# A change to a kernel

A Trainium2 kernel in raw Bass. Each change is traced through the code before it is run; then its result is given, and at the end why.

## The inputs

From the reference program:

~~~python
kernel_name = 'mk_decoder_preln_d1_seqx_r4_3ad1a2'
~~~

The reference program's inputs, by name, type and shape:

~~~text
x: float32 [4, 1024, 256]
ctx_1024: float32 [4, 77, 256]
mask_BxSxS2_ik1: int32 [4, 1024, 77]
L0_attn_Wq: float32 [256, 256]
L0_attn_bq: float32 [256]
L0_attn_Wk: float32 [256, 64]
L0_attn_bk: float32 [64]
L0_attn_Wv: float32 [256, 64]
L0_attn_bv: float32 [64]
L0_attn_Wo: float32 [256, 256]
L0_attn_bo: float32 [256]
L0_xattn_Wq: float32 [16, 256, 64]
L0_xattn_Wk: float32 [16, 256, 64]
L0_xattn_Wv: float32 [16, 256, 64]
L0_xattn_Wo: float32 [1024, 256]
L0_ffn_ln_scale: float32 [256]
L0_ffn_ln_bias: float32 [256]
L0_ffn_gate_w: float32 [8, 256]
L0_ffn_Wg: float32 [8, 256, 512]
L0_ffn_Wu: float32 [8, 256, 512]
L0_ffn_Wd: float32 [8, 512, 256]
L0_ffn_sWg: float32 [256, 512]
L0_ffn_sWu: float32 [256, 512]
L0_ffn_sWd: float32 [512, 256]
~~~

## The kernel

This version passes the check below. Parts that the changes do not touch are left out, as marked.

~~~python
import math
import concourse.bass as bass
from concourse import mybir
from contextlib import ExitStack
F32 = mybir.dt.float32
F32R = mybir.dt.float32r
BF16 = mybir.dt.bfloat16
I32 = mybir.dt.int32
U32 = mybir.dt.uint32
ALU = mybir.AluOpType
ACT = mybir.ActivationFunctionType
AX = mybir.AxisListType
P = 128
D = 256
KD = D // P
B = 4
S = 1024
TB = S // P
# ... lines 19 to 23 left out
NKV = 4
GH = NH // NKV
HD = D // NH
NG = B * NKV
SCALE = HD ** -0.5
NE = 8
# ... lines 30 to 33 left out
VW = 32
# ... lines 35 to 37 left out
HALF = 512
# ... lines 39 to 49 left out
def staggered(eng, n, lags, step):
    depth = max(lags) + 1
    low = depth + 1 + (depth + 1) % 2
# ... lines 53 to 68 left out
        for part, at_row in ((0, 0), (1, HD), (0, 2 * HD)):
# ... lines 70 to 72 left out
def phase_qkv(nc, T):
    X, ident, VA, q_parts, k_parts = T["X"], T["ident"], T["VA"], T["q_parts"], T["k_parts"]
    with ExitStack() as ctx:
        def sb(name, shape, dt=F32):
            return ctx.enter_context(nc.sbuf_tensor(name, shape, dt))
        def sem(name):
            return ctx.enter_context(nc.semaphore(name))
        wq = sb("wq_sb", [P, KD, D])
        wk = sb("wk_sb", [P, KD, NKV * HD])
        wv = sb("wv_sb", [P, KD, NKV * HD])
# ... lines 83 to 91 left out
        part = sb("part", [P, 2, 2, 3, HALF], F32R)
        psT = ctx.enter_context(nc.psum_tensor("psT", [P, 2, HALF], F32))
        psQ = ctx.enter_context(nc.psum_tensor("psQ", [P, 3, HALF], F32))
        psV = ctx.enter_context(nc.psum_tensor("psV", [P, 2, HALF], F32))
# ... lines 96 to 110 left out
        v_done = sem("v_done")
# ... lines 112 to 119 left out
        def _(sp):
# ... lines 121 to 126 left out
            for i in range(NQ):
                e, b = i % 2, i // (S // HALF)
                tokens = slice(i % (S // HALF) * HALF, (i % (S // HALF) + 1) * HALF)
                for m, rows in MS:
                    sp.wait_ge(low_done, i * NM + m + 1)
                    if m < 2:
                        to = q_parts.rearrange("b j g h d n -> b j (g h d) n")[b, :, m * P:(m + 1) * P, tokens]
                    else:
                        to = k_parts.rearrange("b j g d n -> b j (g d) n")[b, :, :, tokens]
# ... lines 136 to 143 left out
        def _(pool):
# ... lines 145 to 165 left out
        def _(dve):
            def step(quad):
# ... lines 168 to 181 left out
                if t := quad(2):
# ... lines 183 to 186 left out
                    for m, rows in MS:
                        dve.wait_ge(high_done, at(i, NM, m + 1))
                        dve.scalar_tensor_tensor(part[0:rows, e, 1, m, :], psQ[0:rows, m, :], bqk[0:rows, m:m + 1],
                                                 part.bitcast(F32)[0:rows, e, 0, m, :], ALU.add, ALU.subtract).then_inc(low_done, 1)
# ... lines 191 to 201 left out
                if t := quad(2):
                    i, e = t
                    dve.wait_ge(v_done, at(i, 1, 1))
# ... lines 205 to 211 left out
        def _(act):
            act.dma_start(wq[:, :, :], T["Wq"].rearrange("(k p) n -> p k n", p=P)).then_inc(w_loaded, 16)
            act.dma_start(wk[:, :, :], T["Wk"].rearrange("(k p) n -> p k n", p=P)).then_inc(w_loaded, 16)
            act.dma_start(wv[:, :, :], T["Wv"].rearrange("(k p) n -> p k n", p=P)).then_inc(w_loaded, 16)
# ... lines 216 to 218 left out
            def step(quad):
                def turned(q):
                    if t := quad(1):
                        i, e = t
                        act.wait_ge(tr_done, at(i, QUAD, q + 1))
                        if q == 0 and not peeled(i, 2):
                            act.wait_ge(v_done, at(i, 1, -1))
                        act.activation(xnT[:, e, :, q * P:(q + 1) * P],
                                       psT[:, q % 2, 0:KD * P].rearrange("p (k n) -> p k n", k=KD), ACT.Copy).then_inc(xnT_done, 1)
                def part1(m, rows):
                    if t := quad(2):
# ... lines 230 to 233 left out
                        act.activation(part[0:rows, e, 0, m, :], psQ[0:rows, m, :], ACT.Identity,
                                       bias=bqk[0:rows, m:m + 1]).then_inc(high_done, 1)
# ... lines 236 to 244 left out
        def _(pe):
            def step(quad):
# ... lines 247 to 255 left out
                def project(m, rows):
                    if t := quad(2):
                        i, e = t
                        if m == 0:
                            pe.wait_ge(xnT_done, at(i, QUAD, QUAD))
                        if not peeled(i, 1):
                            pe.wait_ge(low_done, at(i, NM, m + 1 - NM))
                        for k in range(KD):
                            w = wk[:, k, :] if m == 2 else wq[:, k, m * P:(m + 1) * P]
                            mm = pe.matmul(psQ[0:rows, m, :], w, xnT[:, e, k, :], start=(k == 0), stop=(k == KD - 1))
                        mm.then_inc(proj_done, 1)
# ... lines 267 to 273 left out
                if t := quad(2):
# ... lines 275 to 281 left out
                    mm.then_inc(v_done, 1)
# ... lines 283 to 285 left out
def phase_attention(nc, T):
    VA, OU, QS, KS, m_parts = T["VA"], T["OU"], T["QS"], T["KS"], T["m_parts"]
    loaded = T["loaded"]
    with ExitStack() as ctx:
        def sb(name, shape, dt=F32):
            return ctx.enter_context(nc.sbuf_tensor(name, shape, dt))
        def sem(name):
            return ctx.enter_context(nc.semaphore(name))
# ... lines 294 to 332 left out
        def _(sp):
# ... lines 334 to 337 left out
            def rows(i, slot, half):
                sp.wait_ge(mt_done, 2 * i + half + 1)
                sp.dma_start(m_parts[i, half, :].rearrange("(u k n) -> k u n", k=4, n=32), max_parts_t[:, :]).then_inc(m_stored, 16)
                sp.wait_ge(m_stored, 16 * (2 * i + half + 1))
                for r in range(2):
                    sp.dma_start(QS.bitcast(F32)[r * ROWS + KQ:r * ROWS + KM, slot, :, half * HALF:(half + 1) * HALF],
                                 m_parts[i, half, :].rearrange("(j a r n) -> r j a n", j=2, r=2, n=HALF)[r]).then_inc(rows_set[half], 16)
# ... lines 345 to 349 left out
            for half in range(2):
                sp.wait_ge(rows_set[half], NROWS * NG)
        @block.gpsimd
        def _(pool):
            pool.memset(zero[:, :, :], 0.0).then_inc(zero_set, 1)
            pool.wait_ge(zero_set, 1)
            for rows in (T["xf_rows"], T["acc"]):
                pool.dma_start(rows[NT * P:, :], zero[:, 0, :]).then_inc(spare_cleared, 16)
            def values(i, e):
                if not (isinstance(i, int) and i < 2):
                    pool.wait_ge(pv_done, count(i, NC, -NC))
                    pool.sem_inc(T["waited_pool"], 1)
                pool.tensor_copy(VG[:, e, :, :], VA[:, i, :, :]).then_inc(v_copied, 1)
            def maxima(g):
# ... lines 364 to 370 left out
                pool.tensor_tensor(max_parts[:, 1, :], neg_max[:, :], max_parts[:, 0, :], ALU.subtract).then_inc(m2_done, 1)
# ... lines 372 to 378 left out
        def _(dve):
# ... lines 380 to 384 left out
            def maxima(i, slot, half):
# ... lines 386 to 396 left out
                dve.wait_ge(max_taken, count(i, 2 * NU, 2 * NC * (half + 1)))
# ... lines 398 to 405 left out
        def _(act):
            def take_out(i, half):
                act.wait_ge(pv_done, count(i, NC, TB * (half + 1)))
                act.activation(OU[:, :, :].rearrange("p g (b n) -> p (g b) n", b=B)[:, i, half * HALF:(half + 1) * HALF], psO[:, 0, :],
                               ACT.Copy).then_inc(out_copied, 1)
# ... lines 411 to 426 left out
        def _(pe):
            def pass_a(i, slot, v, r):
# ... lines 429 to 432 left out
                pe.matmul(psA[:, bank_of(slot, m), :], QS[top:top + KQ, slot, h // 2, t * P:(t + 1) * P],
                          KS[top:top + KQ, slot, n * HALF:(n + 1) * HALF], start=True, stop=True).then_inc(a_done, 1)
            def pass_b(i, slot, u, r, first):
                k, a = divmod(u, 2)
                half, c = divmod(k, TB)
# ... lines 438 to 444 left out
            def times_values(i, e, w):
                k, q = divmod(w, 2)
                half, c = divmod(k, TB)
                cols = slice(q * HALF // 2, (q + 1) * HALF // 2)
                if q == 0:
                    pe.wait_ge(exp_done, count(i, NU, 2 * k + 2))
                if c == 0 and q == 0:
                    if half == 0:
                        pe.wait_ge(v_copied, count(i, 1, 1))
                    if half or not (isinstance(i, int) and i < 1):
                        pe.wait_ge(out_copied, count(i, 2, half))
                for h in range(GH):
                    mm = pe.matmul(psO[h * VW:(h + 1) * VW, 0, cols], VG[:, e, c, :], PT[:, k % 4, h, cols],
                                   start=(c == 0 and q == 0), stop=(c == TB - 1 and q == 1))
                if q == 1:
                    mm.then_inc(pv_done, 1)
            def group(i, slot):
                e = slot % 2
                for u in range(NU):
# ... lines 464 to 475 left out
                    elif i:
# ... lines 477 to 481 left out
            for i in range(NG):
                group(i, i % SLOTS)
            for u in range(NU, NU + LAG):
                times_values(NG - 1, 1, u - LAG)
EARLY_TILES = 24
XH = 16
XD = 64
SC = 77
# ... lines 490 to 495 stand in the diff
NEG_RAW = NEG / XSCALE
def phase_self_out(nc, T):
    X, OU, ident = T["X"], T["OU"], T["ident"]
    with ExitStack() as ctx:
        def sb(name, shape, dt=F32):
            return ctx.enter_context(nc.sbuf_tensor(name, shape, dt))
        def sem(name):
            return ctx.enter_context(nc.semaphore(name))
        wo = sb("wo_sb", [P, KD, D])
        bo = sb("bo_sb", [P, D])
        OT = sb("OT", [P, 2, NKV, P])
# ... lines 507 to 512 stand in the diff
        w_in = sem("so_w_in")
        bias_added = sem("so_bias_added")
        sums_in = [sem("so_sums_in_even"), sem("so_sums_in_odd")]
        rows_done = sem("so_rows_done")
        recip_done = sem("so_recip_done")
        norm_done = sem("so_norm_done")
        turned = sem("so_turned")
        turned_in = sem("so_turned_in")
# ... lines 521 to 524 left out
        def _(sp):
            sp.dma_start(wo[:, :, :], T["Wo"].rearrange("(k p) n -> p k n", p=P)).then_inc(w_in, 16)
            sp.dma_start(bo[:, :], T["bo"].rearrange("(a n) -> a n", a=1).to_broadcast([P, D])).then_inc(w_in, 16)
# ... lines 528 to 539 left out
        def _(pool):
            pool.wait_ge(w_in, 32)
# ... lines 542 to 545 left out
        def _(pe):
            pe.wait_ge(w_in, 32)
            def step(tile):
                if t := tile(2):
                    i, e = t
                    pe.wait_ge(turned_in, at(i, 1, 1))
# ... lines 552 to 556 left out
                if t := tile(1):
                    i, e = t
                    pe.wait_ge(norm_done, at(i, 1, 1))
                    if not peeled(i, 2):
                        pe.wait_ge(turned_in, at(i, 1, -1))
                    for k in range(KD):
                        mm = pe.transpose(psU[:, e, k * P:(k + 1) * P], ON[:, e, k * P:(k + 1) * P], ident[:, :])
                    mm.then_inc(turned, 1)
                if t := tile(0):
# ... lines 566 to 569 left out
                    for g in range(NKV):
                        mm = pe.transpose(psR[:, e, g * P:(g + 1) * P], OT[:, e, g, :], ident[:, :])
# ... lines 572 to 574 left out
        def _(dve):
            def step(tile):
                if t := tile(0):
                    i, e = t
                    rows = psR[:, e, :].rearrange("p (h r) -> p h r", r=VW)
                    dve.wait_ge(rows_done, at(i, 1, 1))
                    if not peeled(i, 2):
                        dve.wait_ge(norm_done, at(i, 1, -1))
                        dve.wait_ge(turned, at(i, 1, -1))
                    dve.reciprocal(recip[:, e, :], rows[:, :, HD]).then_inc(recip_done, 1)
                    dve.wait_ge(recip_done, at(i, 1, 1))
                    dve.tensor_tensor(ON[:, e, :].rearrange("p (h d) -> p h d", d=HD), rows[:, :, 0:HD],
# ... lines 587 to 590 left out
                    dve.wait_ge(y_done, at(i, 1, 1))
                    dve.wait_ge(bias_added, at(i, 1, 1))
                    dve.tensor_tensor(X[:, i, :], psY[:, e, 0:D], X[:, i, :], ALU.add).then_inc(x_added, 1)
            staggered(dve, NT, (0, 1, 2), step)
        @block.scalar
        def _(act):
            def copy(i, e):
                act.wait_ge(turned, at(i, 1, 1))
# ... lines 599 to 786 stand in the diff
    with ExitStack() as ctx:
        def sb(name, shape, dt=F32):
            return ctx.enter_context(nc.sbuf_tensor(name, shape, dt))
        def sem(name):
            return ctx.enter_context(nc.semaphore(name))
        mask = sb("mask_sb", [P, 2, SC], I32)
        stats = sb("x_stats", [P, 2, 6])
        mean_var = sb("x_mean_var", [P, 2, 2])
# ... lines 795 to 798 left out
        xnT = [sb(f"x_xnT{part}", [P, 2, KD, P], F32R) for part in range(2)]
        SX = sb("x_scores", [P, 2, XH * SC])
        PX = sb("x_probs", [P, 2, NPK * P])
        row_max = sb("x_row_max", [P, 2, XH])
        neg_max = sb("x_neg_max", [P, 2, XH])
        row_sum = sb("x_row_sum", [P, 2, XH])
        recip = sb("x_recip", [P, XH])
        ET = sb("x_ET", [P, NPK, P])
# ... lines 807 to 814 left out
        psS = ctx.enter_context(nc.psum_tensor("psS", [P, 3, HALF], F32))
        psE = ctx.enter_context(nc.psum_tensor("psE", [P, 3, HALF], F32))
        psX = ctx.enter_context(nc.psum_tensor("psX", [P, 1, HALF], F32))
        psY = ctx.enter_context(nc.psum_tensor("psYx", [P, 1, HALF], F32))
        L_LN, L_XT, L_S, L_SM, L_E, L_Y, L_XF, L_XR, L_RT, L_LM, L_LG = LAGS = range(11)
        EARLY = 6
        RX, LX = slice(D, 2 * D), slice(D, D + NE)
# ... lines 822 to 824 left out
        w_in = sem("n_w_in")
# ... lines 826 to 850 left out
        def by_head(A, e):
            return A[:, e, 0:XH * SC].rearrange("p (h n) -> p h n", n=SC)
        def over_keys(ap):
            return ap.rearrange("p (h a) -> p h a", a=1).to_broadcast([P, XH, SC])
        @block.sync
        def _(sp):
            sp.dma_start(gate[:, :, :], T["gateT"].rearrange("(k p) n -> p k n", p=P)).then_inc(w_in, 16)
            sp.dma_start(affine[:, :, :], T["affine"]).then_inc(w_in, 16)
            mk = T["mask"].rearrange("b (t p) n -> (b t) p n", p=P)
            for n, (w, raw) in enumerate(zip(("sWg", "sWu", "sWd"), T["shared_raw"])):
                sp.dma_start(raw[:, :, :], T[w].rearrange("(k p) n -> p k n", p=P)).then_inc(shared_in, 16)
            def load(i):
                if i >= 2:
                    sp.wait_ge(s_in, 3 * (i - 2) + 3)
                sp.dma_start(mask[:, i % 2, :], mk[i, :, :]).then_inc(mask_in[i % 2], 16)
# ... lines 866 to 872 stand in the diff
                sp.dma_start(T["acc"][i * P:(i + 1) * P, :], X[:, i, :]).then_inc(kept, 16)
            for i in range(NT + L_XF):
                if i < NT:
                    load(i)
                for b in (2, 3):
                    if i == (b - 1) * TB + 3:
                        load_products(b)
                if i >= L_XF:
                    keep(i - L_XF)
            sp.wait_ge(mx_in, 32 * B)
# ... lines 883 to 886 left out
        def _(pool):
            pool.memset(neg_half[:, :], -0.5).then_inc(const, 1)
            pool.wait_ge(const, 1)
            pool.memset(PX[:, :, XH * SC:NPK * P], 0.0).then_inc(const, 1)
            pool.wait_ge(const, 2)
            def step(tile):
                if t := tile(L_S):
                    i, e = t
                    if not peeled(i, 2):
                        pool.wait_ge(exp_done, at(i, XH, -XH))
# ... lines 897 to 904 left out
                if (t := tile(L_E)) and isinstance(t[0], int) and t[0] < len(T["shared_split"]):
                    n = t[0]
                    high, low = T["shared_split"][n]
                    pool.wait_ge(shared_high, n + 1)
                    pool.tensor_tensor(low[:, :, :], T["shared_raw"][n][:, :, :], high[:, :, :], ALU.subtract).then_inc(shared_low, 1)
# ... lines 910 to 918 left out
        def _(pe):
            def step(tile):
                def scores(banks):
                    if t := tile(L_S):
                        i, e = t
                        pe.wait_ge(xt_in, at(i, 1, 1))
                        pe.wait_ge(mx_in, 32 * (i // TB) + 32)
                        for n in banks:
                            first, heads = SBANKS[n]
                            if not peeled(i, 1):
                                pe.wait_ge(s_in, at(i, 3, n - 2))
# ... lines 930 to 936 stand in the diff
                if t := tile(L_XT):
                    i, e = t
                    if not peeled(i, 1):
                        pe.wait_ge(xt_in, at(i, 1, 0))
                    if (t := tile(L_RT)) and not peeled(t[0], 1):
                        pe.wait_ge(rt_in, at(t[0], 1, 0))
                    pe.wait_ge(xn_done, at(i, 1, 1))
                    for k in range(KD):
                        mm = pe.transpose(psX[:, 0, k * P:(k + 1) * P], xn[:, e, k * P:(k + 1) * P], ident[:, :])
                    mm.then_inc(xt_done, 1)
                scores([2])
                if t := tile(L_E):
                    i, e = t
                    pe.wait_ge(scaled, at(i, 1, 1))
                    for n, (first, tiles) in enumerate(EBANKS):
                        if not peeled(i, 1):
                            pe.wait_ge(e_in, at(i, 3, n - 2))
                        for c in range(tiles):
                            mm = pe.transpose(psE[:, n, c * P:(c + 1) * P], PX[:, e, (first + c) * P:(first + c + 1) * P], ident[:, :])
                        mm.then_inc(e_done, 1)
                if t := tile(L_LM):
                    i, e = t
                    if isinstance(i, int) and i == 0:
                        pe.wait_ge(w_in, 32)
# ... lines 961 to 989 left out
        def _(dve):
# ... lines 991 to 996 left out
            def take_stats(n, t, source):
                i, e = t
                out, done, *_ = norm(n, e)
                dve.bn_stats(out, source[:, i, :]).then_inc(done, 1)
            def aggregate(n, t):
# ... lines 1002 to 1005 left out
                dve.bn_aggr(out, source).then_inc(done, 1)
            def add_eps(n, t):
                i, e = t
                _, _, source, source_done, out, done = norm(n, e)
                dve.wait_ge(source_done, at(i, 1, 1))
                dve.tensor_scalar(out, source[:, 1:2], LN_EPS, None, ALU.add).then_inc(done, 1)
            def step(tile):
                if t := tile(L_SM):
# ... lines 1014 to 1017 left out
                    if not peeled(i, 2):
                        dve.wait_ge(exp_done, at(i, XH, -XH))
                    dve.tensor_scalar(neg_max[:, e, :], row_max[:, e, :], -XSCALE, None, ALU.mult).then_inc(neg_done, 1)
                if t := tile(L_E):
                    i, e = t
                    dve.wait_ge(exp_done, at(i, XH, XH))
# ... lines 1024 to 1049 left out
                if t := tile(L_S):
# ... lines 1051 to 1053 left out
                    for n, (first, heads) in enumerate(SBANKS):
                        dve.wait_ge(s_done, at(i, 3, n + 1))
                        dve.sem_inc(T["waited_dve"], 1)
                        dve.copy_predicated(by_head(SX, e)[:, first:first + heads, :],
                                            mask[:, e, :].rearrange("p (a n) -> p a n", a=1).to_broadcast([P, heads, SC]),
                                            psS[:, n, 0:heads * SC].rearrange("p (h n) -> p h n", n=SC)).then_inc(s_in, 1)
                if t := tile(L_XT):
                    i, e = t
                    dve.wait_ge(xt_high, at(i, 1, 1))
                    dve.tensor_tensor(xnT[1][:, e, :, :], psX[:, 0, 0:D].rearrange("p (k n) -> p k n", n=P), xnT[0][:, e, :, :],
                                      ALU.subtract).then_inc(xt_in, 1)
                if t := tile(L_XF):
                    i, e = t
                    dve.wait_ge(n_rstd_done[0], at(i, 1, 1))
                    dve.tensor_scalar(XF[:, i, :], X[:, i, :], n_mean_var[:, 0, e, 0:1], n_rstd[:, 0, e:e + 1],
                                      ALU.subtract, ALU.mult).then_inc(xf_done, 1)
                if t := tile(L_XR):
# ... lines 1071 to 1074 left out
                    dve.tensor_scalar(xr[:, e, :], XF[:, i, :], n_mean_var[:, 1, e, 0:1], n_rstd[:, 1, e:e + 1],
                                      ALU.subtract, ALU.mult).then_inc(xr_done, 1)
# ... lines 1077 to 1083 left out
                if t := tile(L_LN):
# ... lines 1085 to 1088 left out
                    dve.tensor_scalar(xn[:, e, :], X[:, i, :], mean_var[:, e, 0:1], rstd[:, e:e + 1],
                                      ALU.subtract, ALU.mult).then_inc(xn_done, 1)
# ... lines 1091 to 1095 left out
        def _(act):
            def step(tile):
                def exps(heads):
                    if t := tile(L_SM):
# ... lines 1100 to 1103 left out
                        for h in heads:
                            cols = slice(h * SC, (h + 1) * SC)
                            act.activation(PX[:, e, cols], SX[:, e, cols], ACT.Exp, scale=XSCALE, bias=neg_max[:, e, h:h + 1],
                                           accum_out=row_sum[:, e, h:h + 1]).then_inc(exp_done, 1)
                if t := tile(L_LM):
                    i, e = t
                    if isinstance(i, int) and i == 0:
                        act.wait_ge(w_in, 32)
# ... lines 1112 to 1119 left out
                if t := tile(L_E):
                    i, e = t
                    for n, (first, tiles) in enumerate(EBANKS):
# ... lines 1123 to 1125 left out
                        act.activation(ET[:, first:first + tiles, :], psE[:, n, 0:tiles * P].rearrange("p (c n) -> p c n", n=P),
                                       ACT.Copy).then_inc(e_in, 1)
                if t := tile(L_XT):
# ... lines 1129 to 1132 left out
                    act.activation(xnT[0][:, e, :, :], psX[:, 0, 0:D].rearrange("p (k n) -> p k n", n=P), ACT.Copy).then_inc(xt_high, 1)
                if (t := tile(L_S)) and isinstance(t[0], int) and t[0] < len(T["shared_split"]):
                    n = t[0]
                    act.wait_ge(shared_in, 16 * 3)
                    act.activation(T["shared_split"][n][0][:, :, :], T["shared_raw"][n][:, :, :], ACT.Copy).then_inc(shared_high, 1)
                exps(range(EARLY, XH))
            staggered(act, NT, LAGS, step)
FI = 512
KF = FI // P
TOPK_EPS = 1e-5
EARLY_TILES = 24
# ... lines 1144 to 1154 left out
def shared_places(nc, T):
    offset = (nc.sbuf_usable_end - 24 * 1024) // 32 * 32
    T["shared_from"] = offset
    T["shared_split"], T["shared_raw"] = [], []
    for name, shape in (("swg", [P, KD, FI]), ("swu", [P, KD, FI]), ("swd", [P, KF, D])):
        size = 4 * shape[1] * shape[2]
        high = nc.alloc_sbuf_tensor_at(f"{name}_high", shape, F32R, offset=offset)
        low = nc.alloc_sbuf_tensor_at(f"{name}_low", shape, F32R, offset=offset + size)
# ... lines 1163 to 1165 left out
def expert_places(nc, T):
    T["split"] = []
    for weight, tokens in (("WG", "X"), ("WU", "XF")):
        high, low = (nc.alloc_sbuf_tensor_at(f"m_{place}_split", [P, NE, KD, FI], F32R, offset=T["place"][place])
                     for place in (tokens, weight))
        T["split"].append((T[weight], high, low))
def phase_ffn(nc, T):
    ident, LG, WD, tile_expert, slots, tokens = (T[k] for k in ("ident", "LG", "WD", "tile_expert", "slots", "tokens"))
    xf_rows, acc = T["xf_rows"], T["acc"]
    out = T["out"].rearrange("b s d -> (b s) d")
    first = EARLY_TILES * P
    SPLIT, SHARED = T["split"], T["shared_split"]
    swd_kept_rows = T["swd_kept"]
    with ExitStack() as ctx:
        def sb(name, shape, dt=F32):
            return ctx.enter_context(nc.sbuf_tensor(name, shape, dt))
        def sem(name):
            return ctx.enter_context(nc.semaphore(name))
        def psum(name, banks):
            return ctx.enter_context(nc.psum_tensor(name, [P, banks, HALF], F32))
        place = [T["place"]["WD"]]
        def table(name, shape, dt=F32):
# ... lines 1188 to 1196 left out
        psG, psU, psT, psH, psY = psum("m_psG", 2), psum("m_psU", 2), psum("m_psT", 1), psum("m_psH", 1), psum("m_psY", 2)
# ... lines 1198 to 1203 left out
        value = table("r_value", A3)
# ... lines 1205 to 1209 left out
        before = table("r_before", [P, P])
# ... lines 1211 to 1253 left out
        w_in, wd_in = sem("m_w_in"), sem("m_wd_in")
# ... lines 1255 to 1267 left out
        def steps(step, eng, beside=lambda s: None):
# ... lines 1269 to 1281 left out
        def _(sp):
            def rows(n):
# ... lines 1284 to 1341 left out
        def _(pool):
# ... lines 1343 to 1385 left out
        def _(pe):
            def expert_of(i):
                return pe.value_load(tile_expert[0:1, bass.ds(of_slots(i), 1)], min_val=0, max_val=NE - 1)
            def step(tile):
# ... lines 1390 to 1401 left out
                if t := tile(1):
# ... lines 1403 to 1406 left out
                    for n, (bank, done, read) in enumerate(((psG, g_done, silu_done), (psU, u_done, h_done))):
                        if not peeled(i, 2):
                            pe.wait_ge(read, at(i, 1, -1))
# ... lines 1410 to 1414 left out
                        mm.then_inc(done, 1)
# ... lines 1416 to 1462 left out
        def _(dve):
# ... lines 1464 to 1467 left out
            def route():
# ... lines 1469 to 1475 left out
                dve.tensor_tensor(ex[:, :, :], LG[:, :, :], over_e(top[:, :]), ALU.subtract).then_inc(max_off, 1)
# ... lines 1477 to 1552 left out
            def step(tile):
                if t := tile(2):
                    i, e = t
                    dve.wait_ge(ht_high, at(i, 1, 1))
                    dve.tensor_tensor(HL[1][:, e, :, :], psH[:, 0, :].rearrange("p (k n) -> p k n", n=P), HL[0][:, e, :, :],
                                      ALU.subtract).then_inc(ht_in, 1)
# ... lines 1559 to 1563 left out
                if t := tile(0):
                    i, e = t
                    dve.wait_ge(t_high, at(i, 1, 1))
                    dve.tensor_tensor(xT[1][:, e, :, :], psT[:, 0, 0:D].rearrange("p (k n) -> p k n", n=P), xT[0][:, e, :, :],
                                      ALU.subtract).then_inc(t_in, 1)
                if t := tile(2):
# ... lines 1570 to 1582 left out
                    if has_parts(i):
                        x = dve.value_load(tile_expert[0:1, bass.ds(of_slots(i) + 1, 1)], min_val=0, max_val=NE - 1)
                        dve.wait_ge(wd_high, at(i, 1, 2 - EARLY_TILES))
                        dve.tensor_tensor(SHARED[2][1][:, :, :], WD[:, x, :, :], SHARED[2][0][:, :, :], ALU.subtract).then_inc(wd_low, 1)
            chain = route()
            def beside(s):
# ... lines 1589 to 1595 left out
                if 0 <= x < NE:
                    for m, (w, high, low) in enumerate(SPLIT):
                        dve.wait_ge(w_high, 2 * x + m + 1)
                        dve.tensor_tensor(low[:, x, :, :], w[:, x, :, :], high[:, x, :, :], ALU.subtract).then_inc(w_low, 1)
            steps(step, dve, beside)
        @block.scalar
        def _(act):
            def step(tile):
                if t := tile(2):
# ... lines 1605 to 1608 left out
                    act.activation(HL[0][:, e, :, :], psH[:, 0, :].rearrange("p (k n) -> p k n", n=P), ACT.Copy).then_inc(ht_high, 1)
# ... lines 1610 to 1615 left out
                if t := tile(0):
# ... lines 1617 to 1620 left out
                    act.activation(xT[0][:, e, :, :], psT[:, 0, 0:D].rearrange("p (k n) -> p k n", n=P), ACT.Copy).then_inc(t_high, 1)
                if (t := tile(2)) and has_parts(t[0]):
# ... lines 1623 to 1629 left out
                    act.activation(SHARED[2][0][:, :, :], WD[:, x, :, :], ACT.Copy).then_inc(wd_high, 1)
            def beside(s):
# ... lines 1632 to 1635 left out
                if 0 <= x < NE:
                    if x == 0:
                        act.wait_ge(w_in, 16 * 2 * NE)
                    for w, high, low in SPLIT:
                        act.activation(high[:, x, :, :], w[:, x, :, :], ACT.Copy).then_inc(w_high, 1)
            steps(step, act, beside)
def decoder_layer(nc, T):
    with ExitStack() as ctx:
        def dram(name, shape, dt):
            return nc.dram_tensor(name, shape, dt, kind="Internal").ap()
        T["place"] = {}
        def sb(stack, name, shape, dt=F32):
            T["place"][name] = -(-nc.sbuf_base // 32) * 32
            T[name] = stack.enter_context(nc.sbuf_tensor(name, shape, dt))
        T["q_parts"] = dram("q_parts", [B, 2, NKV, GH, HD, S], F32)
        T["k_parts"] = dram("k_parts", [B, 2, NKV, HD, S], F32)
        T["m_parts"] = dram("m_parts", [NG, 2, 2 * GH * HALF], F32)
# ... lines 1653 to 1655 left out
        T["mx_kept"] = dram("mx_kept", [B, 2, P, KD, XH * SC], F32)
        T["mx_in"] = ctx.enter_context(nc.semaphore("mx_in"))
        T["waited_dve"] = ctx.enter_context(nc.semaphore("waited_dve"))
        T["waited_pool"] = ctx.enter_context(nc.semaphore("waited_pool"))
        sb(ctx, "X", [P, NT, D])
        sb(ctx, "ident", [P, P])
        with ExitStack() as attention:
            sb(attention, "VA", [P, NG, TB, VW])
            sb(attention, "OU", [P, NKV, B * S])
            with ExitStack() as stacks:
                sb(stacks, "QS", [P, SLOTS, GH // 2, S], F32R)
                sb(stacks, "KS", [P, SLOTS, S], F32R)
# ... lines 1668 to 1678 stand in the diff
            phase_cross(nc, T)
        with ExitStack() as experts:
            sb(experts, "slots", [P, NTM])
            sb(experts, "tokens", [P, NTM], U32)
            sb(experts, "tile_expert", [P, NTM], I32)
            sb(experts, "WG", [P, NE, KD, FI])
            sb(experts, "WU", [P, NE, KD, FI])
            sb(experts, "WD", [P, NE, KF, D])
            expert_places(nc, T)
            phase_ffn(nc, T)
def kernel(**inputs):
# ... lines 1690 to 1692 left out
    def rows(name):
        return np.ascontiguousarray(inputs[name])
    def per_head(name):
        w = np.asarray(inputs[name])
        return np.ascontiguousarray(w.transpose(1, 0, 2).reshape(w.shape[1], -1))
# ... lines 1698 to 1701 left out
    wo = np.asarray(inputs["L0_attn_Wo"]).reshape(GH, NKV, HD, D).transpose(1, 0, 2, 3)
    wqx = np.asarray(inputs["L0_xattn_Wq"])
    arrays = {
        "x": rows("x"), "ctx": rows("ctx_1024"), "mask": rows("mask_BxSxS2_ik1"),
        "Wq": rows("L0_attn_Wq"), "Wk": rows("L0_attn_Wk"), "Wv": rows("L0_attn_Wv"),
        "bqk": columns(inputs["L0_attn_bq"], inputs["L0_attn_bk"]), "bv": rows("L0_attn_bv"),
        "Wo": np.ascontiguousarray(wo.reshape(D, D)), "bo": rows("L0_attn_bo"),
        "WqxT": np.ascontiguousarray(wqx.transpose(0, 2, 1).reshape(-1, wqx.shape[1])),
        "Wkx": per_head("L0_xattn_Wk"), "Wvx": per_head("L0_xattn_Wv"),
        "Wox": rows("L0_xattn_Wo"),
        "sWg": rows("L0_ffn_sWg"), "sWu": rows("L0_ffn_sWu"), "sWd": rows("L0_ffn_sWd"),
# ... lines 1713 to 1717 left out
    T = {name: nc.dram_tensor(f"in_{name}", a.shape, mybir.dt.from_np(a.dtype), kind="ExternalInput").ap()
         for name, a in arrays.items()}
# ... lines 1720 to 1723 left out
~~~

## The check

Each version is built for the chip and then run in the instruction-level simulator with its race detector on. The run must end, and the outputs must be finite and agree with the reference within bounds. A version can fail by a data race, a semaphore race, a deadlock, NaN or inf, wrong values, a read of memory that it has not written, or a refusal by the build. The simulator fills memory that was never written with NaN and refuses most reads of bytes that still belong to an earlier tile.

## Change 1, to the kernel above

~~~diff
--- before.py
+++ after.py
@@ -490,6 +490,7 @@
 XW = XH * XD
 NPR = XH // 2
 NPK = -(-XH * SC // P)
+CX = B * SC
 SBANKS = [(0, 6), (6, 6), (12, 4)]
 XSCALE = XD ** -0.5
 NEG = -1e10
@@ -507,6 +508,7 @@
         recip = sb("recip", [P, 2, NH])
         ON = sb("ON", [P, 2, D])
         ONT = sb("ONT", [P, 2, KD, P])
+        assert nc.sbuf_base <= T["context_from"]
         psR = ctx.enter_context(nc.psum_tensor("psR", [P, 2, HALF], F32))
         psU = ctx.enter_context(nc.psum_tensor("psU", [P, 2, HALF], F32))
         psY = ctx.enter_context(nc.psum_tensor("psY", [P, 2, HALF], F32))
@@ -599,188 +601,165 @@
                 if not peeled(i, 2):
                     act.wait_ge(y_done, at(i, 1, -1))
                 act.activation(ONT[:, e, :, :], psU[:, e, 0:D].rearrange("p (k n) -> p k n", k=KD), ACT.Copy).then_inc(turned_in, 1)
+            load_context(act, T)
             copy(0, 0)
             copy(1, 1)
             with act.Fori(1, NT // 2) as j:
                 copy(j * 2, 0)
                 copy(j * 2 + 1, 1)
+def context_places(nc, T):
+    sizes = {"cx_keys": [P, NPR, CX], "cx_rows": [SC, B, D], "cx_turned": [P, KD, CX], "cx_wk": [P, KD, XW], "cx_wq": [P, NPR, D],
+             "cx_wv": [P, KD, XW], "cx_wo": [P, NPR, D], "cx_values": [P, NPR, CX]}
+    offset = T["context_from"] = (nc.sbuf_usable_end - sum(4 * math.prod(shape[1:]) for shape in sizes.values())) // 32 * 32
+    T["cx_products"] = nc.alloc_sbuf_tensor_at("cx_products", [P, B, KD, NPK * P], F32, offset=offset)
+    for name, shape in sizes.items():
+        T[name] = nc.alloc_sbuf_tensor_at(name, shape, F32, offset=offset)
+        offset += 4 * math.prod(shape[1:])
+        if name == "cx_wv":
+            assert offset >= T["context_from"] + 4 * B * KD * NPK * P
+def load_context(eng, T):
+    eng.dma_start(T["cx_rows"][:, :, :], T["ctx"].rearrange("b s d -> s b d")).then_inc(T["cx_in"], 16)
+    for name, w in (("cx_wk", "Wkx"), ("cx_wq", "WqxT"), ("cx_wv", "Wvx"), ("cx_wo", "Wox")):
+        eng.dma_start(T[name][:, :, :], T[w].rearrange("(k p) n -> p k n", p=P)).then_inc(T["cx_in"], 16)
 def phase_context(nc, T):
-    ident, MX, VO, mx_kept, mx_in = T["ident"], T["MX"], T["VO"], T["mx_kept"], T["mx_in"]
-    ORDER = [2, 3, 0, 1]
+    ident, VO, mx_kept, mx_in = T["ident"], T["VO"], T["mx_kept"], T["mx_in"]
+    KX, cx, cxT, wk, wq, wv, wo, VX, VT = (T[f"cx_{n}"] for n in ("keys", "rows", "turned", "wk", "wq", "wv", "wo", "values", "products"))
     with ExitStack() as ctx:
-        def sb(name, shape, dt=F32):
-            return ctx.enter_context(nc.sbuf_tensor(name, shape, dt))
         def sem(name):
             return ctx.enter_context(nc.semaphore(name))
-        wk = sb("wkx_sb", [P, KD, XW])
-        wv = sb("wvx_sb", [P, KD, XW])
-        wqT = sb("wqxT_sb", [P, NPR, D])
-        wo = sb("wox_sb", [P, NPR, D])
-        cx = sb("cx", [SC, 2, D])
-        cxT = sb("cxT", [P, KD, SC])
-        KX = sb("cx_keys", [P, 2, NPR, 2 * SC])
-        VZ = sb("cx_values", [P, NPR, P + 2 * SC + P])
-        psT = ctx.enter_context(nc.psum_tensor("psTc", [P, 1, HALF], F32))
-        psK = ctx.enter_context(nc.psum_tensor("psKc", [P, 2, HALF], F32))
-        psV = ctx.enter_context(nc.psum_tensor("psVc", [P, 2, HALF], F32))
-        psM = ctx.enter_context(nc.psum_tensor("psMc", [P, 3, HALF], F32))
-        wk_in, wv_in, wq_in, wo_in = (sem(f"cx_w{n}_in") for n in "kvqo")
-        cleared = sem("cx_cleared")
-        c_in = [sem("cx_in_even"), sem("cx_in_odd")]
-        turned = sem("cx_turned")
-        turned_in = sem("cx_turned_in")
+        MA = nc.alloc_sbuf_tensor_at("cx_mx", [P, B, 2, KD, XH * SC], F32R, offset=T["place"]["MX"])
+        assert nc.sbuf_base <= T["context_from"] and T["place"]["VO"] == T["place"]["MX"] + 4 * 2 * 2 * KD * XH * SC
+        psP = ctx.enter_context(nc.psum_tensor("psPc", [P, 2, HALF], F32))
+        psM = ctx.enter_context(nc.psum_tensor("psMc", [P, 2, 2, HALF], F32))
+        psR = ctx.enter_context(nc.psum_tensor("psRc", [P, 2, HALF], F32))
+        turned, turned_in = sem("cx_turned_done"), sem("cx_turned_in")
         k_done, k_in = sem("cx_k_done"), sem("cx_k_in")
         v_done, v_in = sem("cx_v_done"), sem("cx_v_in")
-        prod_done = sem("cx_prod_done")
-        high_in = sem("cx_high_in")
-        prod_in = [sem("cx_prod_in_act"), sem("cx_prod_in_dve")]
+        m_done, high_in, low_in = sem("cx_m_done"), sem("cx_high_in"), sem("cx_low_in")
+        p_done, p_in = sem("cx_p_done"), [sem("cx_p_in_act"), sem("cx_p_in_dve")]
+        r_done, r_in = sem("cx_r_done"), [sem("cx_r_in_act"), sem("cx_r_in_dve")]
+        padded = sem("cx_padded")
+        UNITS = NPR * KD
+        BACK = B * NPK // 2
         block = ctx.enter_context(nc.Block())
-        NMX = KD * len(SBANKS)
-        NPROD = NMX + NPK // 2
-        def scores_unit(b, v):
-            k, n = divmod(v, len(SBANKS))
-            first, heads = SBANKS[n]
-            cols = slice(first * SC, (first + heads) * SC)
-            return MX[0][:, b % 2, k, cols], MX[1][:, b % 2, k, cols], psM[:, (NPROD * b + v) % 3, 0:heads * SC]
-        def values_unit(b, v):
-            c = 2 * (v - NMX)
-            return VO[:, ORDER[b], c:c + 2, :], psM[:, (NPROD * b + v) % 3, :].rearrange("p (c n) -> p c n", n=D)
-        def by_dve(v):
-            return v < NMX or v % 2 == 1
-        def read_out(u):
-            engine = by_dve(u % NPROD)
-            return prod_in[engine], sum(by_dve(w % NPROD) == engine for w in range(u + 1))
+        def pair_columns(ap, r):
+            return ap[:, :, 2 * r * SC:(2 * r + 2) * SC].rearrange("p b (h n) -> p h b n", h=2)
+        def pair_banks(u):
+            return psM[:, u % 2, :, 0:CX].rearrange("p h (b n) -> p h b n", b=B)
         @block.sync
         def _(sp):
-            for b in range(B):
-                if b >= 2:
-                    sp.wait_ge(turned, b - 1)
-                sp.dma_start(cx[:, b % 2, :], T["ctx"][ORDER[b], :, :]).then_inc(c_in[b % 2], 16)
-                if b == 0:
-                    sp.dma_start(wk[:, :, :], T["Wkx"].rearrange("(k p) n -> p k n", p=P)).then_inc(wk_in, 16)
-                    sp.dma_start(wv[:, :, :], T["Wvx"].rearrange("(k p) n -> p k n", p=P)).then_inc(wv_in, 16)
-                    sp.dma_start(wqT[:, :, :], T["WqxT"].rearrange("(k p) n -> p k n", p=P)).then_inc(wq_in, 16)
-                    sp.dma_start(wo[:, :, :], T["Wox"].rearrange("(k p) n -> p k n", p=P)).then_inc(wo_in, 16)
-            for b in range(2):
-                semaphore, value = read_out(NPROD * b + NMX - 1)
-                sp.wait_ge(semaphore, value)
+            sp.wait_ge(low_in, UNITS)
+            for b in (2, 3):
                 for part in range(2):
-                    sp.dma_start(mx_kept[ORDER[b], part, :, :, :], MX[part][:, b, :, :].bitcast(F32)).then_inc(mx_in, 16)
-                sp.wait_ge(mx_in, 32 * (b + 1))
+                    sp.dma_start(mx_kept[b, part, :, :, :], MA[:, b, part, :, :].bitcast(F32)).then_inc(mx_in, 16)
+            sp.wait_ge(mx_in, 64)
         @block.gpsimd
         def _(pool):
-            pool.memset(VZ[:, :, :], 0.0).then_inc(cleared, 1)
+            pool.wait_ge(m_done, UNITS)
+            pool.wait_ge(v_done, NPR)
+            pool.memset(VT[:, :, :, XH * SC:], 0.0).then_inc(padded, 1)
         @block.tensor
         def _(pe):
-            def prepare(b):
-                pe.wait_ge(c_in[b % 2], 16 * (b // 2 + 1))
-                if b:
-                    pe.wait_ge(turned_in, b)
+            def project(r, w, done):
                 for k in range(KD):
-                    mm = pe.transpose(psT[:, 0, k * SC:(k + 1) * SC], cx[:, b % 2, k * P:(k + 1) * P], ident[0:SC, 0:SC])
-                mm.then_inc(turned, 1)
-                pe.wait_ge(turned_in, b + 1)
-                for w, w_in, psum, done, read in ((wk, wk_in, psK, k_done, k_in), (wv, wv_in, psV, v_done, v_in)):
-                    if b == 0:
-                        pe.wait_ge(w_in, 16)
-                    for r in range(NPR):
-                        if b and r % 4 == 0:
-                            pe.wait_ge(read, 4 * (b - 1) + 2 * (r // 4) + 2)
-                        for k in range(KD):
-                            mm = pe.matmul(psum[:, r // 4, (r % 4) * SC:(r % 4 + 1) * SC], w[:, k, r * P:(r + 1) * P], cxT[:, k, :],
-                                           start=(k == 0), stop=(k == KD - 1))
-                        if r % 4 == 3:
-                            mm.then_inc(done, 1)
-            def products(b):
-                for v in range(NPROD):
-                    u = NPROD * b + v
-                    if u >= 3:
-                        pe.wait_ge(*read_out(u - 3))
-                    if v == 0:
-                        pe.wait_ge(k_in, 4 * b + 4)
-                        pe.wait_ge(wq_in, 16)
-                    if v == NMX:
-                        pe.wait_ge(v_in, 4 * b + 4)
-                        pe.wait_ge(wo_in, 16)
-                    if v < NMX:
-                        k, n = divmod(v, len(SBANKS))
-                        first, heads = SBANKS[n]
-                        for r in range(heads // 2):
-                            mm = pe.matmul(psM[:, u % 3, r * 2 * SC:(r + 1) * 2 * SC], wqT[:, first // 2 + r, k * P:(k + 1) * P],
-                                           KX[:, b % 2, first // 2 + r, :], start=True, stop=True)
-                    else:
-                        for half in range(2):
-                            c = 2 * (v - NMX) + half
-                            pairs = [r for r in range(NPR) if 2 * SC * r < P * (c + 1) and 2 * SC * (r + 1) > P * c]
-                            for r in pairs:
-                                window = P * c - 2 * SC * r + P
-                                mm = pe.matmul(psM[:, u % 3, half * D:(half + 1) * D], VZ[:, r, window:window + P], wo[:, r, :],
-                                               start=(r == pairs[0]), stop=(r == pairs[-1]))
-                    mm.then_inc(prod_done, 1)
-            prepare(0)
+                    mm = pe.matmul(psP[:, r % 2, 0:CX], w[:, k, r * P:(r + 1) * P], cxT[:, k, :], start=(k == 0), stop=(k == KD - 1))
+                mm.then_inc(done, 1)
+            def by_heads(u, w, x, done):
+                r, k = divmod(u, KD)
+                for h in range(2):
+                    rows = slice(h * XD, (h + 1) * XD)
+                    mm = pe.matmul(psM[:, u % 2, h, 0:CX], w[rows, r, k * P:(k + 1) * P], x[rows, r, :], start=True, stop=True)
+                mm.then_inc(done, 1)
+            def scores(u):
+                if u >= 2:
+                    pe.wait_ge(low_in, u - 1)
+                by_heads(u, wq, KX, m_done)
+            pe.wait_ge(T["cx_in"], 16 * 5)
             for b in range(B):
-                if b + 1 < B:
-                    prepare(b + 1)
-                products(b)
+                for k in range(KD):
+                    mm = pe.transpose(psP[:, k, b * SC:(b + 1) * SC], cx[:, b, k * P:(k + 1) * P], ident[0:SC, 0:SC])
+            mm.then_inc(turned, 1)
+            pe.wait_ge(turned_in, 1)
+            for r in range(NPR):
+                if r >= 2:
+                    pe.wait_ge(k_in, r - 1)
+                project(r, wk, k_done)
+            for r in range(NPR):
+                if r == 0:
+                    pe.wait_ge(k_in, NPR - 1)
+                scores(KD * r)
+                if r < 2:
+                    pe.wait_ge(k_in, NPR - 1 + r)
+                else:
+                    pe.wait_ge(v_in, r - 1)
+                project(r, wv, v_done)
+                if r == NPR - 2:
+                    pe.wait_ge(k_in, NPR)
+                scores(KD * r + 1)
+            for u in range(UNITS):
+                if u < 2:
+                    pe.wait_ge(low_in, UNITS - 1 + u)
+                else:
+                    pe.wait_ge(p_in[u % 2], u // 2)
+                if u % KD == 0:
+                    pe.wait_ge(v_in, u // KD + 1)
+                by_heads(u, wo, VX, p_done)
+            for engine in p_in:
+                pe.wait_ge(engine, UNITS // 2)
+            pe.wait_ge(padded, 1)
+            for n in range(BACK):
+                b, pair = divmod(n, NPK // 2)
+                if n >= 2:
+                    pe.wait_ge(r_in[n % 2], n // 2)
+                for half in range(2):
+                    for k in range(KD):
+                        mm = pe.transpose(psR[:, n % 2, half * D + k * P:half * D + (k + 1) * P],
+                                          VT[:, b, k, (2 * pair + half) * P:(2 * pair + half + 1) * P], ident[:, :])
+                mm.then_inc(r_done, 1)
+        def back(n):
+            b, pair = divmod(n, NPK // 2)
+            return VO[:, b, 2 * pair:2 * pair + 2, :], psR[:, n % 2, :].rearrange("p (c n) -> p c n", n=D)
         @block.vector
         def _(dve):
-            def prepare(b):
-                for q in range(2):
-                    dve.wait_ge(v_done, 2 * b + q + 1)
-                    if b:
-                        dve.wait_ge(prod_done, NPROD * b)
-                    for half in range(2):
-                        rows = slice(half * XD, (half + 1) * XD)
-                        dve.tensor_copy(VZ[rows, 4 * q:4 * q + 4, P + half * SC:P + (half + 1) * SC],
-                                        psV[rows, q, 0:4 * SC].rearrange("p (r n) -> p r n", n=SC)).then_inc(v_in, 1)
-            def take_in(b):
-                for v in range(NPROD):
-                    if v < NMX:
-                        high, low, source = scores_unit(b, v)
-                        dve.wait_ge(high_in, NMX * b + v + 1)
-                        dve.tensor_tensor(low, source, high, ALU.subtract).then_inc(prod_in[1], 1)
-                    elif by_dve(v):
-                        to, source = values_unit(b, v)
-                        dve.wait_ge(prod_done, NPROD * b + v + 1)
-                        dve.tensor_copy(to, source).then_inc(prod_in[1], 1)
-            dve.memset(KX[:, :, :, :], 0.0).then_inc(cleared, 1)
-            dve.wait_ge(cleared, 2)
-            for b in range(B):
-                prepare(b)
-                take_in(b)
+            def low(u):
+                r, k = divmod(u, KD)
+                dve.wait_ge(high_in, u + 1)
+                dve.tensor_tensor(pair_columns(MA[:, :, 1, k, :], r), pair_banks(u), pair_columns(MA[:, :, 0, k, :], r),
+                                  ALU.subtract).then_inc(low_in, 1)
+            for r in range(NPR):
+                low(KD * r)
+                dve.wait_ge(v_done, r + 1)
+                dve.tensor_copy(VX[:, r, :], psP[:, r % 2, 0:CX]).then_inc(v_in, 1)
+                low(KD * r + 1)
+            dve.wait_ge(m_done, UNITS)
+            for u in range(1, UNITS, 2):
+                dve.wait_ge(p_done, u + 1)
+                dve.tensor_copy(pair_columns(VT[:, :, u % KD, :], u // KD), pair_banks(u)).then_inc(p_in[1], 1)
+            dve.wait_ge(mx_in, 64)
+            for n in range(1, BACK, 2):
+                dve.wait_ge(r_done, n + 1)
+                to, source = back(n)
+                dve.tensor_copy(to, source).then_inc(r_in[1], 1)
         @block.scalar
         def _(act):
-            def prepare(b):
-                act.wait_ge(turned, b + 1)
-                if b:
-                    act.wait_ge(v_done, 2 * b)
-                act.activation(cxT[:, :, :], psT[:, 0, 0:KD * SC].rearrange("p (k n) -> p k n", n=SC), ACT.Copy).then_inc(turned_in, 1)
-                for q in range(2):
-                    act.wait_ge(k_done, 2 * b + q + 1)
-                    if b >= 2:
-                        act.wait_ge(prod_done, NPROD * (b - 2) + NMX)
-                    for half in range(2):
-                        rows = slice(half * XD, (half + 1) * XD)
-                        act.activation(KX[rows, b % 2, 4 * q:4 * q + 4, half * SC:(half + 1) * SC],
-                                       psK[rows, q, 0:4 * SC].rearrange("p (r n) -> p r n", n=SC), ACT.Copy).then_inc(k_in, 1)
-            def take_in(b):
-                for v in range(NPROD):
-                    if v == 0 and b >= 2:
-                        act.wait_ge(mx_in, 32 * (b - 1))
-                    if v < NMX:
-                        high, _, source = scores_unit(b, v)
-                        act.wait_ge(prod_done, NPROD * b + v + 1)
-                        act.activation(high, source, ACT.Copy).then_inc(high_in, 1)
-                    elif not by_dve(v):
-                        to, source = values_unit(b, v)
-                        act.wait_ge(prod_done, NPROD * b + v + 1)
-                        act.activation(to, source, ACT.Copy).then_inc(prod_in[0], 1)
-            act.wait_ge(cleared, 2)
-            prepare(0)
-            for b in range(B):
-                if b + 1 < B:
-                    prepare(b + 1)
-                take_in(b)
+            act.wait_ge(turned, 1)
+            act.activation(cxT[:, :, :], psP[:, :, 0:CX], ACT.Copy).then_inc(turned_in, 1)
+            for r in range(NPR):
+                act.wait_ge(k_done, r + 1)
+                act.activation(KX[:, r, :], psP[:, r % 2, 0:CX], ACT.Copy).then_inc(k_in, 1)
+            for u in range(UNITS):
+                r, k = divmod(u, KD)
+                act.wait_ge(m_done, u + 1)
+                act.activation(pair_columns(MA[:, :, 0, k, :], r), pair_banks(u), ACT.Copy).then_inc(high_in, 1)
+            act.wait_ge(v_done, NPR)
+            for u in range(0, UNITS, 2):
+                act.wait_ge(p_done, u + 1)
+                act.activation(pair_columns(VT[:, :, u % KD, :], u // KD), pair_banks(u), ACT.Copy).then_inc(p_in[0], 1)
+            act.wait_ge(mx_in, 64)
+            for n in range(0, BACK, 2):
+                act.wait_ge(r_done, n + 1)
+                to, source = back(n)
+                act.activation(to, source, ACT.Copy).then_inc(r_in[0], 1)
 def phase_cross(nc, T):
     X, XF, LG, ident, MX, VO = T["X"], T["XF"], T["LG"], T["ident"], T["MX"], T["VO"]
     mx_kept, mx_in = T["mx_kept"], T["mx_in"]
@@ -866,7 +845,7 @@
             def load_products(b):
                 sp.wait_ge(mx_in, 32 * b)
                 for part in range(2):
-                    sp.dma_start(MX[part][:, b % 2, :, :].bitcast(F32), mx_kept[b, part, :, :, :]).then_inc(mx_in, 16)
+                    sp.dma_start(MX[:, b % 2, part, :, :].bitcast(F32), mx_kept[b, part, :, :, :]).then_inc(mx_in, 16)
             def keep(i):
                 sp.wait_ge(xf_done, i + 1)
                 sp.dma_start(T["xf_rows"][i * P:(i + 1) * P, :], XF[:, i, :]).then_inc(kept, 16)
@@ -930,7 +909,7 @@
                             for k in range(KD):
                                 for a, b in PRODUCTS:
                                     mm = pe.matmul(psS[:, n, 0:heads * SC], xnT[a][:, e, k, :],
-                                                   MX[b][:, i // TB % 2, k, first * SC:(first + heads) * SC],
+                                                   MX[:, i // TB % 2, b, k, first * SC:(first + heads) * SC],
                                                    start=(k == 0 and (a, b) == PRODUCTS[0]), stop=(k == KD - 1 and (a, b) == PRODUCTS[-1]))
                             mm.then_inc(s_done, 1)
                 scores([0, 1])
@@ -1668,11 +1647,13 @@
                 T["loaded"] = [stacks.enter_context(nc.semaphore(f"loaded_{e}")) for e in ("even", "odd")]
                 phase_qkv(nc, T)
                 phase_attention(nc, T)
+            context_places(nc, T)
+            T["cx_in"] = ctx.enter_context(nc.semaphore("cx_in"))
             phase_self_out(nc, T)
         sb(ctx, "XF", [P, NT, D])
         sb(ctx, "LG", [P, NT, NE])
         with ExitStack() as cross:
-            T["MX"] = [cross.enter_context(nc.sbuf_tensor(f"MX_{part}", [P, 2, KD, XH * SC], F32R)) for part in ("high", "low")]
+            sb(cross, "MX", [P, 2, 2, KD, XH * SC], F32R)
             sb(cross, "VO", [P, B, NPK, D])
             phase_context(nc, T)
             shared_places(nc, T)
~~~

### Trace

**Step 1. Hunks.**
- `CX = B * SC` = 308.
- `phase_self_out`: an assert on `sbuf_base`, and `load_context(act, T)` ahead of `copy(0, 0)`. It issues five DMAs on the ACT queue against `T["cx_in"]`.
- `context_places` and `load_context` are new: nine fixed-place tensors, with `cx_products` laid over the first ones.
- `phase_context` is rewritten: PSUM `psP` (2 banks), `psM` (4), `psR` (2); new semaphores; `MA` laid over MX and VO.
- `phase_cross`: MX becomes one tensor `[P, 2, 2, KD, XH*SC]`, indexed slot first, then part.
- `decoder_layer`: `context_places`, `cx_in`, and `sb(cross, "MX", ...)`.

**Step 2. Bytes of the context area.**
Per partition: keys 8·308·4 = 9856, rows 4096, turned 2464, wk 8192, wq 8192, wv 8192, wo 8192, values 9856. The sum is 59040. The end of wv is 40992. `cx_products` takes 4·2·1280·4 = 40960, so the inner assert holds and products stops 32 bytes before wo.

Does the area fit? Below it lie X 32768, ident 512, XF 32768, LG 1024, MX 2·2·2·1232·4 = 39424 and VO 4·10·256·4 = 40960, which makes 147456. The total is 206496. The Trainium skill's SBUF page gives about 208 KiB usable, 212992, leaving 6496 less alignment and any small fixed base. The old phase needed 147456 + 58408 = 205864 and passed, so growth is 632 bytes. The assert is expected to hold, though the exact `sbuf_usable_end` is not printed.

In self_out: 33280 + VA 16384 + OU 65536 + about 11.4 KB is near 126.6 KB, below about 153.9 KB.

**Step 3. MA over MX and VO.**
MA is 4·2·2·1232·4 = 78848 bytes. Batches 0 and 1 fill exactly MX's 39424; batches 2 and 3 fill the first 39424 bytes of VO. 39424 is 1232·32, so the place equality assert holds. MX's index `[slot, part, k, col]` has the strides of `MA[b, part, k, col]`, so cross reads what was written. The old ORDER kept 2 and 3 in DRAM too. Overlaid fixed-place tensors already occur in `expert_places`.

**Step 4. Early loads.**
Five DMAs of 16 each give 80, and `pe.wait_ge(T["cx_in"], 16 * 5)` takes the full total, so no partial count is trusted. The destination lies above every self_out tensor. Do attention's tenants still use those bytes? That phase's Block has ended, and its row DMAs are waited by `sp.wait_ge(rows_set[half], NROWS * NG)`. The semaphore lives in `ctx`, so it survives into phase_context. Shapes: ctx `[77, 4, 256]`, Wkx `[P, 2, 1024]`, WqxT `[P, 8, 256]`; all match.

**Step 5. Turn and keys.**
Transposes put b's 77 columns in `psP[:, k, b*77...]`, last column 308. ACT copies `[P, 2, 308]`, and PE waits `turned_in` 1. Keys r = 0, 1 use banks 0, 1. At r = 2 PE waits `k_in` 1 (key 0 copied), and at r = 7 `k_in` 6. Good.

**Step 6. Score units and values projection.**
`by_heads` contracts 64 partitions at rows 0 and 64. The PSUM page warns that different row tiles writing one bank collide. Here h picks the bank, `psM[:, u % 2, h, ...]`, so row tile 0 only ever meets banks h = 0 and row tile 64 banks h = 1. Closed. Both operands start on the same partition. The product for head 2r+h is the 64-row sum that the old zero-padded KX gave.

r = 0: PE waits `k_in` 7; scores(0); v0 goes to psP bank 0 (key 6 copied); scores(1). r = 1: scores(2) waits `low_in` 1; v1 waits `k_in` 8 for bank 1. r = 2: v2 waits `v_in` 1. r = 7: scores(14) waits `low_in` 13, v7 waits `v_in` 6, scores(15) waits `low_in` 14. DVE runs low(2r), copy v r, low(2r+1), the same order as PE. ACT finishes eight keys, then the highs. No cycle.

ACT and DVE read one psM bank pair in turn, since low(u) waits `high_in` u+1. The next write to the pair waits low of u. ACT on u+1 uses the other pair.

**Step 7. Operand patterns.**
Is `p h b n` legal? MA has free steps 77, 4928, 1 with counts 2, 4, 77: three free dims. The scalar-operand page names tensor_tensor's layout as three 3-D patterns. With the partition count carried apart, three free dims fit. Low has one PSUM tensor and one SBUF tensor, so the rule of one PSUM input holds. The F32R outputs are as before.

**Step 8. Reuse of keys..wv by products.**
Readers of that area are the opening transposes (cx), scores (KX, wq) and projections (wk, wv, cxT). DVE waits `m_done` 16 and then p_done. ACT has passed `m_done` 16 and waits `v_done` 8. Pool waits both. ACT's own KX and cxT writes precede through PE's `k_in` and `turned_in` waits. wo and VX stay outside the overlay.

Units u = 0, 1 wait `low_in` 15, 16; u = 2 waits `p_in[0]` 1; u = 15 waits `p_in[1]` 7. `v_in` waits run 1..8. Even units have k = 0 on ACT, odd ones k = 1 on DVE, and `pair_banks` matches.

**Step 9. Transposing back.**
Columns 0..1231 are written by r = 0..7, and 1232..1279 by Pool's memset. PE waits both `p_in` at 8 and `padded`. BACK = 20. n = 0 gives b 0, chunks 0 and 1; n = 7 gives b 1, chunks 4 and 5; n = 19 gives b 3, chunks 8 and 9. The output `half*256 + k*128` reads back as `(c n)` with n = 256. `r_in[n % 2]` ≥ n//2 frees the bank.

Could VO overwrite MA 2, 3 too soon? SP waits `low_in` 16, issues four DMAs, and both writers wait `mx_in` 64, the full count. Closed.

**Step 10. Cross phase.**
`mx_in` starts at 64 as before. load_products(2) waits 64 and brings it to 96; (3) waits 96 and brings it to 128; PE's 32·(i//8)+32 fits. At i = 11, `s_in` 30 shows tile 9 done before slot 0 is rewritten. No other use of the old MX list is printed; left-out lines cannot be judged.

**Step 11. Weighing.**
PSUM is 2 + 4 + 2 = 8 banks exactly. No fault followed from any step. The riskiest access is VO over MA batches 2 and 3, closed by `dve.wait_ge(mx_in, 64)` and ACT's twin. The residual risks are the few KiB of space and the builder's view of the overlays. The forecast is a pass.

Verdict before the run: it passes the check (chance of passing: 87 in 100).

### Result

The version read memory that it had not written, or went out of bounds.

~~~text
RuntimeError: Attempt to read data for sbuf tensor MX (id: 49) accessed memory that's potentially conflicting with
  - cx_mx_11535 (line 630, 
~~~

## Trying a fix

The message, cut after "(line 630,", says that a read of `MX` met bytes belonging to `cx_mx_11535`; line 630 of the changed file is the allocation of `MA`. ACT and DVE write the products of all four batches through `MA`. Batches 0 and 1 fill exactly the 39424 bytes of `MX`, and `phase_cross` then reads them through `MX`, which never wrote them. `load_products` rewrites only batches 2 and 3. The addresses and strides agree; the owning tensor does not. A repair must make writer and reader one tensor. Each high or low instruction spans four batches, so writing through `MX` would mean splitting them. Passing `MA` on as `T["MX"]` covers the matmuls and the reloads, while the stack tensor only reserves space. At the other printed overlays, `VO` and `cx_products` are written under their own names before being read.

~~~diff
--- before.py
+++ after.py
@@ -628,5 +628,5 @@
         def sem(name):
             return ctx.enter_context(nc.semaphore(name))
-        MA = nc.alloc_sbuf_tensor_at("cx_mx", [P, B, 2, KD, XH * SC], F32R, offset=T["place"]["MX"])
+        MA = T["MX"] = nc.alloc_sbuf_tensor_at("cx_mx", [P, B, 2, KD, XH * SC], F32R, offset=T["place"]["MX"])
         assert nc.sbuf_base <= T["context_from"] and T["place"]["VO"] == T["place"]["MX"] + 4 * 2 * 2 * KD * XH * SC
         psP = ctx.enter_context(nc.psum_tensor("psPc", [P, 2, HALF], F32))
~~~

`phase_cross` fetches `T["MX"]` after `phase_context` has run, so its matmuls and reloads use the tensor that wrote batches 0 and 1. Its indices `i // TB % 2` and `b % 2` stay in the first two batches, clear of `VO`. Space, strides and semaphore counts do not change. The remaining risk is a later overlay fault hidden by this stop, or an ownership record coarser than bytes, since `VO` overwrites the other half of `MA`. A pass is likely. Chance of passing: 86 in 100.

The patched version passed the check.

The run confirms that reading and reloading through the tensor that wrote the bytes satisfies the check, and no second fault showed; it was not run on a chip. The patch only quiets the check: every address, instruction and wait stays as it was, and the program moves the same data. It adds no order and gives up no part of the change. The stack tensor still reserves the space.

## Why change 1 failed

The deciding rule is in the check's text, and the refused read bears it out: most reads of bytes that still belong to an earlier tile are refused. Ownership goes by tensor, not by address. Before the change, `phase_context` wrote and `phase_cross` read the same two tensors in the `T["MX"]` list. By the code, a chip would have read the intended values in the failing version.

The trace in hindsight. Step 3 went wrong. It found that "MX's index `[slot, part, k, col]` has the strides of `MA[b, part, k, col]`, so cross reads what was written" and closed there. Equal addresses were taken as enough, although the check stated that most reads of bytes that still belong to an earlier tile are refused. The question to ask was which tensor wrote slot 0 before tile 0, and which tensor reads it.

The precedent in the same step is true as a statement but did not carry over. `expert_places` overlays tensors, but in the printed lines `phase_ffn` writes each overlaid tensor, and reads `high` back, through its own entry in `T["split"]`.

Step 10 checked the counts for `load_products` and did not ask how batches 0 and 1 reach the reader. Step 11 then named VO over batches 2 and 3 as the riskiest access. The waits it cites do hold: the `MA` bytes beneath `VO` are stored to DRAM before `VO` is written. It did list "the builder's view of the overlays" as a residual risk, but the refusal came from the simulator during the run.

To carry over. When a change lays a second tensor over an existing allocation, list for each region which tensor object writes it last and which object the next phase reads through. In this checker matching offsets and strides do not make a read through the other tensor legal.
